# A change to a kernel

A Trainium2 kernel in raw Bass. Each change is traced through the code before it is run; then its result is given, and at the end why.

## The inputs

The reference program's inputs, by name, type and shape:

~~~text
x: float32 [8, 256, 128]
ctx_1024: float32 [8, 256, 128]
mask_BxS2_bf1: bool [8, 256]
L0_xattn_w_q: float32 [128, 128]
L0_xattn_w_k: float32 [128, 128]
L0_xattn_w_v: float32 [128, 128]
L0_xattn_w_o: float32 [128, 128]
L0_ffn_w_gate: int32 [384, 128]
L0_ffn_w_up: int32 [384, 128]
L0_ffn_w_down: int32 [128, 384]
~~~

## The kernel

This version passes the check below. Parts that the changes do not touch are left out, as marked.

~~~python
from contextlib import ExitStack
import concourse.bass as bass
from concourse import mybir
F32 = mybir.dt.float32
BF16 = mybir.dt.bfloat16
I32 = mybir.dt.int32
U8 = mybir.dt.uint8
ALU = mybir.AluOpType
ACT = mybir.ActivationFunctionType
AX = mybir.AxisListType
P = 128
HEADS = 16
DK = 8
PARTS = 3
PRODUCTS = 6
Q_GROUPS = ((2, 1, 3), (1, 4, 2), (0, 1, 1))
K_GROUPS = ((0, 1, 3), (3, 2, 2), (4, 1, 1))
SPREAD = DK * PRODUCTS
MASK_ROW = SPREAD
SHIFT_ROW = MASK_ROW + 1
MAX_ROWS = MASK_ROW + 1
ROWS = SHIFT_ROW + 2
HALF_ROWS = 64
RING = 16
LANES = 4
QUADS = HEADS // LANES
VCOLS = 32
V_RING = 4
WEIGHT_SCALE = 1.0 / 127.0
EPS = 1e-5
ONES_PAIR = 1.0 + 0x3F80 / 2.0**23
def build(nc, x, ctxT, mask, wkq_in, wvo_in, wff_in, out):
    _, B, TT, D = x.shape
    S = TT * P
    HALF = HEADS // 2
    CH = 3
    LAST = B - 1
    SCALE = float(DK) ** -0.5
    with ExitStack() as ctx:
        def sb(name, shape, dt):
            return ctx.enter_context(nc.sbuf_tensor(name, shape, dt))
        def bank(name):
            return ctx.enter_context(nc.psum_tensor(name, [P, 512], F32))
        def sem(name):
            return ctx.enter_context(nc.semaphore(name))
        score_bank = [bank(f"score_bank{i}") for i in range(2)]
        max_bank = [bank(f"max_bank{i}") for i in range(2)]
        pv_bank, post_bank, ffn_bank, prep_bank = (bank(f"{n}_bank") for n in ("pv", "post", "ffn", "prep"))
        k_rows = [nc.dram_tensor(f"k_rows{b}", [SPREAD, HEADS * S], BF16, kind="Internal") for b in range(B)]
        q_rows = [nc.dram_tensor(f"q_rows{b}", [SPREAD, HEADS * S], BF16, kind="Internal") for b in range(B)]
        ident = sb("ident", [P, P], F32)
        ident_bf = sb("ident_bf", [P, P], BF16)
        minus_half = sb("minus_half", [P, B * TT], F32)
        wkq = sb("wkq", [P, 2, D], F32)
        wvo = sb("wvo", [P, 2, D], F32)
        wff_int = sb("wff_int", [P, CH * 3, P], I32)
        wff = sb("wff", [P, CH * 3, P], F32)
        mask_u8 = sb("mask_u8", [B, S], U8)
        mask_f = sb("mask_f", [B, S], F32)
        mask_bias = sb("mask_bias", [B, S], BF16)
        x_all = sb("x_all", [P, B, TT, D], F32)
        ctx_all = sb("ctx_all", [P, B, S], F32)
        x1 = sb("x1", [P, B, TT, D], F32)
        y = sb("y", [P, B, TT, D], F32)
        q_ops = [sb(f"q_ops{i}", [P, HEADS, S], BF16) for i in range(2)]
        k_ops = [sb(f"k_ops{i}", [P, HEADS, S], BF16) for i in range(2)]
        v_ops = [sb(f"v_ops{i}", [P, TT, HEADS // 2, 2, VCOLS], F32) for i in range(V_RING)]
        kq_f = sb("kq_f", [P, 2 * S], F32)
        kq_rest = sb("kq_rest", [P, 2 * S], F32)
        kq_parts = sb("kq_parts", [P, 2, PARTS, 2 * S], BF16)
        stats1 = sb("stats1", [P, B, TT, 6], F32)
        moments1 = sb("moments1", [P, B, TT, 2], F32)
        var1 = sb("var1", [P, B * TT], F32)
        rstd1 = sb("rstd1", [P, B * TT], F32)
        xn1 = sb("xn1", [P, TT, D], F32)
        xn1_t = sb("xn1_t", [P, S], F32)
        stats2 = sb("stats2", [P, TT, 6], F32)
        moments2 = sb("moments2", [P, TT, 2], F32)
        var2 = sb("var2", [P, TT], F32)
        rstd2 = sb("rstd2", [P, TT], F32)
        xn2 = sb("xn2", [P, TT, D], F32)
        xn2_t = sb("xn2_t", [P, S], F32)
        neg_max = sb("neg_max", [P, 2, TT, HEADS], F32)
        max_parts = sb("max_parts", [P, 2, TT, 2, HALF], BF16)
        max_t = [sb(f"max_t{g}", [2 * HALF, S], BF16) for g in range(2)]
        probs = sb("probs", [P, RING, TT, S], F32)
        pv_t = sb("pv_t", [P, 2, S], F32)
        recip = sb("recip", [P, 4 * LANES, 2], F32)
        attn = sb("attn", [P, TT, 2, LANES, 2, DK], F32)
        attn_t = sb("attn_t", [P, S], F32)
        tanh = sb("tanh", [P, 2, S], F32)
        gated = sb("gated", [P, 2, S], F32)
        hidden = sb("hidden", [P, 2, CH, S], F32)
        x_in = [sem(f"x_in{i}") for i in range(3)]
        ctx_in = [sem(f"ctx_in{i}") for i in range(4)]
        wkq_loaded, wvo_loaded, wff_loaded, mask_loaded = (sem(f"{w}_loaded") for w in ("wkq", "wvo", "wff", "mask"))
        k_bounced = [sem(f"k_bounced{b}") for b in range(B)]
        q_bounced = [sem(f"q_bounced{b}") for b in range(B)]
        k_spread = [sem(f"k_spread{b}") for b in range(B)]
        q_spread = [sem(f"q_spread{b}") for b in range(B)]
# ... lines 101 to 106 left out
        v_zero23, v_filled23 = sem("v_zero23"), sem("v_filled23")
# ... lines 108 to 118 left out
        xn1_t_ready, xn2_t_ready, attn_t_ready = sem("xn1_t_ready"), sem("xn2_t_ready"), sem("attn_t_ready")
        v_ready, max_t_ready, tanh_ready = sem("v_ready"), sem("max_t_ready"), sem("tanh_ready")
        max_done = sem("max_done")
        stats1_done, moments1_done, var1_done = sem("stats1_done"), sem("moments1_done"), sem("var1_done")
# ... lines 123 to 133 left out
        def rows(ops, b, n):
            first = HALF_ROWS * (b % 2)
            return ops[(b // 2) % 2][first:first + n]
        def x_wait(eng, b):
            eng.wait_ge(x_in[min(b, 2)], 16)
        def ctx_wait(eng, b):
            eng.wait_ge(ctx_in[(0, 1, 2, 2, 3, 3, 3, 3)[b]], 16)
        def from_dram(eng, b, side):
            dram, ops, wrote, landed = ((q_rows, q_ops, q_bounced, q_spread), (k_rows, k_ops, k_bounced, k_spread))[side]
            eng.wait_ge(wrote[b], 16 * PARTS)
            if b >= 4:
                eng.wait_ge(scores_ready, HEADS * (b - 3))
            eng.dma_start(rows(ops, b, SPREAD).rearrange("r h s -> r (h s)"), dram[b].ap()).then_inc(landed[b], 16)
        def half_from_dram(eng, side, g):
            dram, ops, landed = ((q_rows, q_ops, q_half), (k_rows, k_ops, k_half))[side]
            eng.dma_start(rows(ops, 0, SPREAD)[:, HALF * g:HALF * (g + 1)].rearrange("r h s -> r (h s)"),
                          dram[0].ap()[:, HALF * S * g:HALF * S * (g + 1)]).then_inc(landed[g], 16)
        def spread_mask(eng, b):
            first = HALF_ROWS * (b % 2) + MASK_ROW
            eng.dma_start(k_ops[(b // 2) % 2][first:first + 1],
                          mask_bias[b:b + 1, :].rearrange("o (n s) -> o n s", n=1).broadcast_to([1, HEADS, S]))\
                .then_inc(k_spread[b], 16)
        @block.sync
        def _(sp):
            def to_dram(b, side, part):
                dram, groups, landed = ((q_rows, Q_GROUPS, q_bounced), (k_rows, K_GROUPS, k_bounced))[side]
                first, stride, n = groups[part]
                of = kq_parts[:, b % 2, part, S * (1 - side):S * (2 - side)]
                to = dram[b].ap()
                row = HEADS * S
                sp.dma_start(bass.AP(to.tensor, first * DK * row, [(S, P), (stride * DK * row, n), (1, S)]),
                             bass.AP(of.tensor, of.offset, [of.ap[0], (0, n), of.ap[1]])).then_inc(landed[b], 16)
            def spread_shift(b, g):
                first = HALF_ROWS * (b % 2) + SHIFT_ROW
                sp.wait_ge(max_t_ready, 2 * b + g + 1)
                sp.dma_start(q_ops[(b // 2) % 2][first:first + 2, HALF * g:HALF * (g + 1)], max_t[g][:, :])\
                    .then_inc(shift_spread[b][g], 16)
            def store(b):
                sp.wait_ge(y_done, b + 1)
                sp.dma_start(out[:, b], y[:, b]).then_inc(stored, 16)
# ... lines 174 to 196 left out
            from_dram(sp, 1, 1)
            spread_mask(sp, 1)
            from_dram(sp, 1, 0)
            sp.dma_start(wff_int[:, :, :], wff_in).then_inc(wff_loaded, 16)
            spread_shift(0, 0)
            sp.dma_start(ctx_all[:, 4:B], ctxT[:, 4:B]).then_inc(ctx_in[3], 16)
            for b in range(B):
                spread_shift(b, 1)
                if b + 2 < B:
                    for side in (1, 0):
                        for part, done in enumerate((part1_done, part2_done, part3_done)):
                            sp.wait_ge(done, b + 1)
                            to_dram(b + 2, side, part)
                if b >= 3:
                    store(b - 3)
                if b + 2 < B:
                    if b == 0:
                        sp.wait_ge(k_filled[1], 1)
                        sp.wait_ge(q_filled[1], 1)
                    from_dram(sp, b + 2, 1)
                    spread_mask(sp, b + 2)
                    from_dram(sp, b + 2, 0)
                if b + 1 < B:
                    spread_shift(b + 1, 0)
            for b in range(B - 3, LAST):
                store(b)
            for t in range(TT):
                sp.wait_ge(y_done, B + t)
                sp.dma_start(out[:, LAST, t], y[:, LAST, t]).then_inc(stored, 16)
            sp.wait_ge(stored, 16 * (B + 1))
        @block.tensor
        def _(pe):
            def scores(b, k, t):
                n = HEADS * b + k
                if t == 0:
                    if k % HALF == 0:
                        pe.wait_ge(shift_spread[b][k // HALF], 16)
                    if n >= 2:
                        pe.wait_ge(probs_ready, n - 1)
                mm = pe.matmul(score_bank[k % 2][:, t * S:(t + 1) * S], rows(k_ops, b, ROWS)[:, k, t * P:(t + 1) * P],
                               rows(q_ops, b, ROWS)[:, k, :], start=True, stop=True)
                if t == TT - 1:
                    mm.then_inc(scores_ready, 1)
            def max_scores(b, k, t):
                n = HEADS * b + k
                if t == 0:
                    if b == 0 and k % HALF == 0:
                        pe.wait_ge(k_spread[0], 16)
                        pe.wait_ge(k_half[k // HALF], 16)
                        pe.wait_ge(q_half[k // HALF], 16)
                    elif k == 0:
                        pe.wait_ge(k_spread[b], 32)
                        pe.wait_ge(q_spread[b], 16)
                    if n >= 2:
                        pe.wait_ge(max_done, n - 1)
                mm = pe.matmul(max_bank[k % 2][:, t * S:(t + 1) * S],
                               rows(q_ops, b, MAX_ROWS)[:, k, t * P:(t + 1) * P],
                               rows(k_ops, b, MAX_ROWS)[:, k, :], start=True, stop=True)
                if t == TT - 1:
                    mm.then_inc(max_scores_ready, 1)
            def turn_xn1(b, to):
                pe.wait_ge(xn1_done, b + 1)
                for t in range(TT):
                    mm = pe.transpose(to[:, t * P:(t + 1) * P], xn1[:, t], ident[:, :])
                mm.then_inc(xn1_turned, 1)
            def project_k(b, to):
                ctx_wait(pe, b)
                return pe.matmul(to, wkq[:, 0], ctx_all[:, b], start=True, stop=True)
            def project_q(b, to):
                pe.wait_ge(xn1_t_ready, b + 1)
                return pe.matmul(to, wkq[:, 1], xn1_t[:, :], start=True, stop=True)
            def project_v(b, to):
                for t in range(TT):
                    mm = pe.matmul(to[:, t * P:(t + 1) * P], ctx_all[:, b, t * P:(t + 1) * P], wvo[:, 0],
                                   start=True, stop=True)
                mm.then_inc(v_proj, 1)
            def turn_max(b, g, to):
                pe.wait_ge(max_part2, 2 * b + g + 1)
                turned = to[:, :].bitcast(BF16)
                for t in range(TT):
                    mm = pe.transpose(turned[0:2 * HALF, t * P:(t + 1) * P],
                                      max_parts[:, g, t].rearrange("p i h -> p (i h)"), ident_bf[:, :])
                mm.then_inc(max_turned, 1)
            def times_v(b, quad, to):
                pe.wait_ge(probs_ready, HEADS * b + LANES * (quad + 1))
                if quad == 0:
                    pe.wait_ge(v_ready, b + 1)
                    if b:
                        pe.wait_ge(pv_copied, b)
                g, s = quad // 2, quad % 2
                for t in range(TT):
                    for lane in range(LANES):
                        mm = pe.matmul(to[VCOLS * lane:VCOLS * (lane + 1), g * S:(g + 1) * S],
                                       v_ops[b % V_RING][:, t, LANES * g + lane, s],
                                       probs[:, (LANES * quad + lane) % RING, t],
                                       start=t == 0 and (quad == 0 or (b == LAST and quad == 2)),
                                       stop=t == TT - 1 and (quad == QUADS - 1 or (b == LAST and quad == 1)),
                                       skip_group_check=True)
                mm.then_inc(pv_done, 1)
            def turn_pv(b):
                pe.wait_ge(pv_copied, b + 1)
                if b == 0:
                    pe.wait_ge(max_t_ready, 1)
                else:
                    pe.wait_ge(xn2_t_ready, b)
                for t in range(TT):
                    for g in range(2):
                        n = 2 * t + g
                        mm = pe.transpose(post_bank[:, n * P:(n + 1) * P], pv_t[:, g, t * P:(t + 1) * P], ident[:, :])
                mm.then_inc(pv_turned, 1)
            def turn_pv_half(b, g):
                pe.wait_ge(pv_copied, b + g + 1)
                if g == 0:
                    pe.wait_ge(xn2_t_ready, b)
                else:
                    pe.wait_ge(attn_done, b + 1)
                for t in range(TT):
                    n = 2 * t + g
                    mm = pe.transpose(post_bank[:, n * P:(n + 1) * P], pv_t[:, g, t * P:(t + 1) * P], ident[:, :])
                mm.then_inc(pv_turned, 1)
            def turn_attn(b):
                pe.wait_ge(attn_done, b + (1 if b < LAST else 2))
                for t in range(TT):
                    mm = pe.transpose(post_bank[:, t * P:(t + 1) * P],
                                      attn[:, t].rearrange("p g l s d -> p (g l s d)"), ident[:, :])
                mm.then_inc(attn_turned, 1)
            def project_attn(b):
                pe.wait_ge(attn_t_ready, b + 1)
                for t in range(TT):
                    mm = pe.matmul(post_bank[:, t * P:(t + 1) * P], attn_t[:, t * P:(t + 1) * P], wvo[:, 1],
                                   start=True, stop=True)
                mm.then_inc(attn_proj, 1)
            def turn_xn2(b):
                pe.wait_ge(xn2_done, b + 1)
                for t in range(TT):
                    mm = pe.transpose(post_bank[:, t * P:(t + 1) * P], xn2[:, t], ident[:, :])
                mm.then_inc(xn2_turned, 1)
            def project_gate(b, c, to):
                pe.wait_ge(xn2_t_ready, b + 1)
                return pe.matmul(to[:, 0:S], wff[:, 2 * c], xn2_t[:, :], start=True, stop=True)
            def project_up(b, c, to):
                pe.matmul(to[:, S:2 * S], wff[:, 2 * c + 1], xn2_t[:, :], start=True, stop=True).then_inc(gate_up, 1)
            def project_gate_up(b, c, to):
                project_gate(b, c, to)
                project_up(b, c, to)
            def project_down(b, t, to):
                pe.wait_ge(hidden_done, CH * (b + 1))
                for c in range(CH):
                    mm = pe.matmul(to[:, t * P:(t + 1) * P], hidden[:, b % 2, c, t * P:(t + 1) * P], wff[:, 2 * CH + c],
                                   start=c == 0, stop=c == CH - 1)
                if t == TT - 1:
                    mm.then_inc(down_done, 1)
            def project_down_by_chunk(b, to):
                for c in range(CH):
                    pe.wait_ge(hidden_done, CH * b + c + 1)
                    for t in range(TT):
                        mm = pe.matmul(to[t][:, 0:P], hidden[:, b % 2, c, t * P:(t + 1) * P], wff[:, 2 * CH + c],
                                       start=c == 0, stop=c == CH - 1)
                        if c == CH - 1:
                            mm.then_inc(down_done, 1)
            def both(b, k):
                for n in (k, k + 1):
                    for t in range(TT):
                        scores(b, n, t)
                        if b < LAST:
                            max_scores(b + 1, n, t)
            def keep_warm(n, to):
                for _ in range(n):
                    pe.matmul(to[:, 0:P], ident_bf[:, :], ident_bf[:, :], start=True, stop=True)
            def max_head(b, k):
                for t in range(TT):
                    max_scores(b, k, t)
            pe.wait_ge(ident_ready, 2)
            keep_warm(18, pv_bank)
            pe.wait_ge(wkq_loaded, 16)
            project_k(0, score_bank[0][:, 0:S]).then_inc(k_proj, 1)
            project_k(1, max_bank[0][:, 0:S]).then_inc(k_proj, 1)
            keep_warm(16, pv_bank)
            turn_xn1(0, score_bank[1])
            keep_warm(6, pv_bank)
            project_q(0, ffn_bank[:, 0:S]).then_inc(q_proj, 1)
            pe.wait_ge(wvo_loaded, 16)
            project_v(0, post_bank)
            turn_xn1(1, prep_bank)
            keep_warm(6, pv_bank)
            project_q(1, score_bank[1][:, 0:S]).then_inc(q_proj, 1)
            pe.wait_ge(v_ready, 1)
            project_v(1, post_bank)
            keep_warm(40, pv_bank)
            pe.wait_ge(k_rest, 2)
            for k in range(HEADS):
                max_head(0, k)
                keep_warm(4, pv_bank)
                if k == 3:
                    turn_xn1(2, prep_bank)
                if k == 6:
                    pe.wait_ge(xn1_t_ready, 3)
                    project_k(2, prep_bank[:, 0:S])
                    project_q(2, prep_bank[:, S:2 * S]).then_inc(kq_proj, 1)
                if k == 9:
                    pe.wait_ge(v_ready, 2)
                    turn_max(0, 0, post_bank)
                if k == 11:
                    pe.wait_ge(kq_copied, 1)
                    turn_xn1(3, prep_bank)
                if k == 14:
                    pe.wait_ge(xn1_t_ready, 4)
                    project_k(3, prep_bank[:, 0:S])
                    project_q(3, prep_bank[:, S:2 * S]).then_inc(kq_proj, 1)
            pe.wait_ge(q_rest, 2)
            for b in range(LAST):
                prep = b < B - 4
                both(b, 0)
                if b == 0:
                    keep_warm(8, post_bank)
                if b >= 2:
                    turn_xn2(b - 2)
                if b == 0:
                    pe.wait_ge(kq_copied, 2)
                elif b + 2 < B:
                    pe.wait_ge(v_ready, b + 3)
                else:
                    pe.wait_ge(max_t_ready, 2 * b + 1)
                turn_max(b, 1, prep_bank)
                if b >= 1:
                    times_v(b - 1, 3, pv_bank)
                both(b, 2)
                if b == 0:
                    keep_warm(4, post_bank)
                    pe.wait_ge(max_t_ready, 2)
                    project_v(2, prep_bank)
                elif prep:
                    pe.wait_ge(max_t_ready, 2 * b + 2)
                    turn_xn1(b + 4, prep_bank)
                if b >= 3:
                    project_down(b - 3, 0, ffn_bank)
                    project_down(b - 3, 1, ffn_bank)
                both(b, 4)
                if b == 0:
                    keep_warm(4, post_bank)
                    pe.wait_ge(v_ready, 3)
                    turn_xn1(4, prep_bank)
                if b >= 1:
                    turn_pv(b - 1)
                if b >= 2:
                    if b >= 3:
                        pe.wait_ge(y_done, b - 2)
                    else:
                        pe.wait_ge(wff_ready, 1)
                    project_gate_up(b - 2, 0, ffn_bank)
                both(b, 6)
                if prep:
                    pe.wait_ge(xn1_t_ready, b + 5)
                    project_k(b + 4, prep_bank[:, 0:S])
                    project_q(b + 4, prep_bank[:, S:2 * S]).then_inc(kq_proj, 1)
                if b >= 1:
                    turn_attn(b - 1)
                both(b, 8)
                times_v(b, 0, pv_bank)
                if prep:
                    pe.wait_ge(kq_copied, b + 3)
                else:
                    pe.wait_ge(max_t_ready, 2 * b + 2)
                turn_max(b + 1, 0, prep_bank)
                if b >= 1:
                    project_attn(b - 1)
                both(b, 10)
                if b == 0:
                    keep_warm(8, post_bank)
                if b >= 2:
                    pe.wait_ge(hidden_done, CH * (b - 2) + 1)
                    project_gate_up(b - 2, 1, ffn_bank)
                both(b, 12)
                times_v(b, 1, pv_bank)
                if b + 3 < B:
                    pe.wait_ge(max_t_ready, 2 * b + 3)
                    project_v(b + 3, prep_bank)
                both(b, 14)
                if b >= 2:
                    pe.wait_ge(hidden_done, CH * (b - 2) + 2)
                    project_gate_up(b - 2, 2, ffn_bank)
                times_v(b, 2, pv_bank)
            b = LAST
            both(b, 0)
            turn_xn2(b - 2)
            pe.wait_ge(max_t_ready, 2 * b + 1)
            turn_max(b, 1, prep_bank)
            times_v(b - 1, 3, pv_bank)
            both(b, 2)
            turn_pv(b - 1)
            project_down(b - 3, 0, ffn_bank)
            project_down(b - 3, 1, ffn_bank)
            both(b, 4)
            turn_attn(b - 1)
            pe.wait_ge(max_done, HEADS * B)
            project_gate_up(b - 2, 0, max_bank[0])
            both(b, 6)
            project_attn(b - 1)
            project_gate_up(b - 2, 1, max_bank[1])
            both(b, 8)
            times_v(b, 0, pv_bank)
            pe.wait_ge(y_done, b - 2)
            project_gate_up(b - 2, 2, ffn_bank)
            both(b, 10)
            turn_xn2(b - 1)
            times_v(b, 1, pv_bank)
            both(b, 12)
            times_v(b, 2, prep_bank)
            both(b, 14)
            turn_pv_half(b, 0)
            pe.wait_ge(hidden_done, CH * (b - 2) + 1)
            project_gate_up(b - 1, 0, max_bank[0])
            times_v(b, 3, prep_bank)
            pe.wait_ge(hidden_done, CH * (b - 2) + 2)
            project_gate_up(b - 1, 1, max_bank[1])
            turn_pv_half(b, 1)
            pe.wait_ge(hidden_done, CH * (b - 2) + 3)
            project_gate_up(b - 1, 2, ffn_bank)
            turn_attn(b)
            project_down(b - 2, 0, pv_bank)
            project_attn(b)
            project_down(b - 2, 1, pv_bank)
            project_down(b - 1, 0, prep_bank)
            turn_xn2(b)
            project_down(b - 1, 1, prep_bank)
            pe.wait_ge(probs_ready, HEADS * B)
            project_gate(b, 0, score_bank[0]).then_inc(gate_last, 1)
            project_up(b, 0, score_bank[1])
            project_gate(b, 1, max_bank[0]).then_inc(gate_last, 1)
            project_up(b, 1, max_bank[1])
            project_gate(b, 2, ffn_bank).then_inc(gate_last, 1)
            project_up(b, 2, post_bank)
            pe.wait_ge(y_done, b - 1)
            project_down_by_chunk(b, (pv_bank, score_bank[0]))
        @block.scalar
        def _(act):
            def exp(b, k):
                n = HEADS * b + k
                if k % LANES == 0 and n >= RING:
                    act.wait_ge(pv_done, n // LANES - RING // LANES + 1)
                act.wait_ge(scores_ready, n + 1)
                act.activation(probs[:, k % RING].rearrange("p t s -> p (t s)"), score_bank[k % 2][:, :], ACT.Exp,
                               scale=SCALE).then_inc(probs_ready, 1)
            def copy_max_t(b, g, of):
                act.wait_ge(max_turned, 2 * b + g + 1)
                if b:
                    act.wait_ge(shift_spread[b - 1][g], 16)
                act.activation(max_t[g][:, :], of[:, :].bitcast(BF16)[0:2 * HALF, 0:S], ACT.Copy)\
                    .then_inc(max_t_ready, 1)
            def copy_pv(b):
                act.wait_ge(pv_done, QUADS * (b + 1))
                if b:
                    act.wait_ge(pv_turned, b)
                act.activation(pv_t[:, :, :].rearrange("p g s -> p (g s)"), pv_bank[:, :], ACT.Copy)\
                    .then_inc(pv_copied, 1)
            def copy_pv_half(b, g, of):
                act.wait_ge(pv_done, QUADS * b + 2 * (g + 1))
                act.wait_ge(pv_turned, b)
                act.activation(pv_t[:, g], of[:, g * S:(g + 1) * S], ACT.Copy).then_inc(pv_copied, 1)
            def copy_attn_t(b):
                act.wait_ge(attn_turned, b + 1)
                if b:
                    act.wait_ge(attn_proj, b)
                act.activation(attn_t[:, :], post_bank[:, 0:S], ACT.Copy).then_inc(attn_t_ready, 1)
            def copy_xn1_t(b, of):
                act.wait_ge(xn1_turned, b + 1)
                if b:
                    if b <= 2:
                        act.wait_ge(q_proj, b)
                    else:
                        act.wait_ge(kq_proj, b - 2)
                act.activation(xn1_t[:, :], of[:, 0:S], ACT.Copy).then_inc(xn1_t_ready, 1)
            def copy_xn2_t(b):
                act.wait_ge(xn2_turned, b + 1)
                if b:
                    act.wait_ge(gate_up, CH * b)
                act.activation(xn2_t[:, :], post_bank[:, 0:S], ACT.Copy).then_inc(xn2_t_ready, 1)
            def copy_kq(b):
                act.wait_ge(kq_proj, b - 1)
                if b > 2:
                    act.wait_ge(rest_done, b - 2)
                act.activation(kq_f[:, :], prep_bank[:, :], ACT.Copy).then_inc(kq_copied, 1)
            def part1(b, part, proj, of, lo, done):
                act.wait_ge(proj, b + 1)
                act.activation(kq_parts[:, b, part, lo:lo + S], of, ACT.Copy).then_inc(done, 1)
            def place_v(b, of):
                act.wait_ge(v_proj, b + 1)
                if b < 2:
                    act.wait_ge(v_filled, b + 1)
                elif b < V_RING:
                    act.wait_ge(v_filled23, b - 1)
                else:
                    act.wait_ge(pv_done, QUADS * (b - V_RING + 1))
                to = v_ops[b % V_RING][:, :, :, :, :]
                act.activation(bass.AP(to.tensor, to.offset, [to.ap[0], (2 * VCOLS, TT * HEADS // 2), (VCOLS + DK, 2),
                                                              (1, DK)]),
                               of[:, 0:TT * D].rearrange("p (n s d) -> p n s d", s=2, d=DK), ACT.Copy)\
                    .then_inc(v_ready, 1)
            def fill_v(i):
                to = v_ops[i][:, :, :, :, :]
                act.activation(to.rearrange("p t n s c -> p (t n s c)"),
                               ident[:, 0:1].broadcast_to([P, TT * HEADS * VCOLS]), ACT.Copy, scale=0.0)\
                    .then_inc(v_zero23, 1)
                act.wait_ge(v_zero23, i - 1)
                act.activation(bass.AP(to.tensor, to.offset + 2 * DK, [to.ap[0], (2 * VCOLS, TT * HEADS // 2),
                                                                       (VCOLS + 1, 2)]),
                               ident[:, 0:1].rearrange("p (a b) -> p a b", a=1).broadcast_to([P, TT * HEADS // 2, 2]),
                               ACT.Copy, bias=1.0, scale=0.0).then_inc(v_filled23, 1)
            def gate_tanh(b, c, of):
                n = CH * b + c
                act.wait_ge(gate_up, n + 1)
                if n >= 2:
                    act.wait_ge(gated_done, n - 1)
                act.activation(tanh[:, n % 2], of[:, 0:S], ACT.Tanh, scale=0.5 * WEIGHT_SCALE).then_inc(tanh_ready, 1)
            def last_gate_tanh(c, of):
                n = CH * LAST + c
                act.wait_ge(gate_last, c + 1)
                act.wait_ge(gated_done, n - 1)
                act.activation(tanh[:, n % 2], of[:, 0:S], ACT.Tanh, scale=0.5 * WEIGHT_SCALE).then_inc(tanh_ready, 1)
            act.dma_start(wkq[:, :, :], wkq_in).then_inc(wkq_loaded, 16)
            act.dma_start(wvo[:, :, :], wvo_in).then_inc(wvo_loaded, 16)
            act.dma_start(mask_u8[:, :], mask).then_inc(mask_loaded, 16)
            act.wait_ge(ident_ready, 1)
            act.activation(tanh[:, 0, 0:1], ident[:, 0:1], ACT.Exp).then_inc(table_loaded, 1)
            act.activation(k_ops[1][:, :, :].rearrange("p h s -> p (h s)").bitcast(F32),
                           ident[:, 0:1].broadcast_to([P, HEADS * S // 2]), ACT.Copy, bias=ONES_PAIR, scale=0.0)\
                .then_inc(k_filled[1], 1)
            part1(0, 0, k_proj, score_bank[0][:, 0:S], 0, k_part1)
            part1(0, 1, k_rest, kq_rest[:, 0:S], 0, k_part2)
            part1(1, 0, k_proj, max_bank[0][:, 0:S], 0, k_part1)
            copy_xn1_t(0, score_bank[1])
            part1(0, 0, q_proj, ffn_bank[:, 0:S], S, q_part1)
            part1(1, 1, k_rest, kq_f[:, 0:S], 0, k_part2)
            part1(0, 1, q_rest, kq_rest[:, S:2 * S], S, q_part2)
            act.wait_ge(mask_ready, 1)
            act.wait_ge(k_filled[0], 1)
            spread_mask(act, 0)
            act.wait_ge(k_bounced[0], 16 * PARTS)
            for g in range(2):
                half_from_dram(act, 1, g)
            place_v(0, post_bank)
            copy_xn1_t(1, prep_bank)
            part1(1, 0, q_proj, score_bank[1][:, 0:S], S, q_part1)
            part1(1, 1, q_rest, kq_f[:, S:2 * S], S, q_part2)
            place_v(1, post_bank)
            fill_v(2)
            fill_v(3)
            copy_xn1_t(2, prep_bank)
            copy_kq(2)
            copy_max_t(0, 0, post_bank)
            copy_xn1_t(3, prep_bank)
            act.wait_ge(wff_loaded, 16)
            act.activation(wff[:, :, :], wff_int[:, :, :], ACT.Copy).then_inc(wff_ready, 1)
            copy_kq(3)
            for b in range(LAST):
                exp(b, 0)
                exp(b, 1)
                if b >= 2:
                    copy_xn2_t(b - 2)
                copy_max_t(b, 1, prep_bank)
                exp(b, 2)
                exp(b, 3)
                if b >= 1:
                    copy_pv(b - 1)
                else:
                    place_v(2, prep_bank)
                exp(b, 4)
                exp(b, 5)
                if b < B - 4:
                    copy_xn1_t(b + 4, prep_bank)
                if b >= 2:
                    gate_tanh(b - 2, 0, ffn_bank)
                exp(b, 6)
                exp(b, 7)
                if b < B - 4:
                    copy_kq(b + 4)
                if b >= 1:
                    copy_attn_t(b - 1)
                exp(b, 8)
                exp(b, 9)
                copy_max_t(b + 1, 0, prep_bank)
                exp(b, 10)
                exp(b, 11)
                if b >= 2:
                    gate_tanh(b - 2, 1, ffn_bank)
                exp(b, 12)
                exp(b, 13)
                if b + 3 < B:
                    place_v(b + 3, prep_bank)
                exp(b, 14)
                exp(b, 15)
                if b >= 2:
                    gate_tanh(b - 2, 2, ffn_bank)
            b = LAST
            exp(b, 0)
            exp(b, 1)
            copy_xn2_t(b - 2)
            copy_max_t(b, 1, prep_bank)
            copy_pv(b - 1)
            for k in range(2, 6):
                exp(b, k)
            copy_attn_t(b - 1)
            gate_tanh(b - 2, 0, max_bank[0])
            exp(b, 6)
            exp(b, 7)
            gate_tanh(b - 2, 1, max_bank[1])
            exp(b, 8)
            exp(b, 9)
            gate_tanh(b - 2, 2, ffn_bank)
            exp(b, 10)
            exp(b, 11)
            copy_xn2_t(b - 1)
            exp(b, 12)
            exp(b, 13)
            copy_pv_half(b, 0, pv_bank)
            exp(b, 14)
            exp(b, 15)
            gate_tanh(b - 1, 0, max_bank[0])
            copy_pv_half(b, 1, prep_bank)
            gate_tanh(b - 1, 1, max_bank[1])
            copy_attn_t(b)
            gate_tanh(b - 1, 2, ffn_bank)
            copy_xn2_t(b)
            last_gate_tanh(0, score_bank[0])
            last_gate_tanh(1, max_bank[0])
            last_gate_tanh(2, ffn_bank)
        @block.vector
        def _(dve):
            def head_max(b, k):
                dve.wait_ge(max_scores_ready, HEADS * b + k + 1)
                dve.tensor_reduce(neg_max[:, b % 2, :, k], max_bank[k % 2][:, :].rearrange("p (t s) -> p t s", t=TT),
                                  AX.X, ALU.max, negate=True).then_inc(max_done, 1)
            def parts_of_max(b, g):
                of = neg_max[:, b % 2, :, HALF * g:HALF * (g + 1)]
                dve.wait_ge(max_done, HEADS * b + HALF * (g + 1))
                dve.tensor_copy(max_parts[:, g, :, 0], of).then_inc(max_part1, 1)
                dve.wait_ge(max_part1, 2 * b + g + 1)
                dve.tensor_tensor(max_parts[:, g, :, 1], of, max_parts[:, g, :, 0], ALU.subtract)\
                    .then_inc(max_part2, 1)
            def stats_of_x(b):
                x_wait(dve, b)
                for t in range(TT):
                    ins = dve.bn_stats(stats1[:, b, t], x_all[:, b, t])
                ins.then_inc(stats1_done, 1)
            def moments_of_x(b):
                dve.wait_ge(stats1_done, b + 1)
                for t in range(TT):
                    ins = dve.bn_aggr(moments1[:, b, t], stats1[:, b, t])
                ins.then_inc(moments1_done, 1)
            def eps_of_x(b):
                dve.wait_ge(moments1_done, b + 1)
                dve.tensor_scalar(var1[:, TT * b:TT * (b + 1)], moments1[:, b, :, 1], EPS, None, ALU.add)\
                    .then_inc(var1_done, 1)
            def normalise_x(b):
                dve.wait_ge(rstd1_done, b + 1)
                if b:
                    dve.wait_ge(xn1_turned, b)
                for t in range(TT):
                    n = TT * b + t
                    ins = dve.tensor_scalar(xn1[:, t], x_all[:, b, t], moments1[:, b, t, 0:1], rstd1[:, n:n + 1],
                                            ALU.subtract, ALU.mult)
                ins.then_inc(xn1_done, 1)
            def rest(b, part1, of, to, lo, done):
                dve.wait_ge(part1, b + 1)
                dve.tensor_tensor(to[:, lo:lo + S], of, kq_parts[:, b, 0, lo:lo + S], ALU.subtract).then_inc(done, 1)
            def part3(part2, lo, done):
                dve.wait_ge(part2, 1)
                dve.tensor_tensor(kq_parts[:, 0, 2, lo:lo + S], kq_rest[:, lo:lo + S], kq_parts[:, 0, 1, lo:lo + S],
                                  ALU.subtract).then_inc(done, 1)
            def reciprocals(b):
                dve.wait_ge(pv_turned, b + 1)
                turned = post_bank[:, :].rearrange("p (n c) -> p n c", c=VCOLS)
                dve.reciprocal(recip[:, :, :], turned[:, :, 2 * DK:2 * DK + 2]).then_inc(recip_done, 1)
            def normalise(b):
                dve.wait_ge(recip_done, b + 1)
                turned = post_bank[:, :].rearrange("p (n c) -> p n c", c=VCOLS)
                n = 2 * TT * LANES
                dve.tensor_tensor(attn[:, :, :, :, :, :].rearrange("p t g l s d -> p (t g l) s d"),
                                  turned[:, :, 0:2 * DK].rearrange("p n (s d) -> p n s d", s=2),
                                  recip[:, :, :].rearrange("p n (s o) -> p n s o", o=1).broadcast_to([P, n, 2, DK]),
                                  ALU.mult).then_inc(attn_done, 1)
            def reciprocals_of_half(b, g):
                dve.wait_ge(pv_turned, b + g + 1)
                turned = post_bank[:, :].rearrange("p (t g l c) -> p t g l c", t=TT, g=2, l=LANES)
                dve.reciprocal(recip[:, :, :].rearrange("p (t g l) s -> p t g l s", t=TT, g=2)[:, :, g],
                               turned[:, :, g, :, 2 * DK:2 * DK + 2]).then_inc(recip_done, 1)
            def normalise_half(b, g):
                dve.wait_ge(recip_done, b + g + 1)
                turned = post_bank[:, :].rearrange("p (t g l c) -> p t g l c", t=TT, g=2, l=LANES)
                scale = recip[:, :, :].rearrange("p (t g l) (s o) -> p t g l s o", t=TT, g=2, o=1)
                for t in range(TT):
                    ins = dve.tensor_tensor(attn[:, t, g], turned[:, t, g, :, 0:2 * DK].rearrange("p l (s d) -> p l s d", s=2),
                                            scale[:, t, g].broadcast_to([P, LANES, 2, DK]), ALU.mult)
                ins.then_inc(attn_done, 1)
            def residual(b):
                dve.wait_ge(attn_proj, b + 1)
                dve.tensor_tensor(x1[:, b], post_bank[:, 0:TT * D].rearrange("p (t d) -> p t d", t=TT), x_all[:, b],
                                  ALU.add).then_inc(x1_done, 1)
            def stats_of_x1(b):
                dve.wait_ge(x1_done, b + 1)
                for t in range(TT):
                    ins = dve.bn_stats(stats2[:, t], x1[:, b, t])
                ins.then_inc(stats2_done, 1)
            def moments_of_x1(b):
                dve.wait_ge(stats2_done, b + 1)
                if b:
                    dve.wait_ge(xn2_done, b)
                for t in range(TT):
                    ins = dve.bn_aggr(moments2[:, t], stats2[:, t])
                ins.then_inc(moments2_done, 1)
            def eps_of_x1(b):
                dve.wait_ge(moments2_done, b + 1)
                dve.tensor_scalar(var2[:, :], moments2[:, :, 1], EPS, None, ALU.add).then_inc(var2_done, 1)
            def hide(b, c, of):
                n = CH * b + c
                dve.wait_ge(tanh_ready, n + 1)
                dve.scalar_tensor_tensor(out=gated[:, n % 2], in0=tanh[:, n % 2], scalar=1.0, in1=of[:, 0:S],
                                         op0=ALU.add, op1=ALU.mult).then_inc(gated_done, 1)
                dve.wait_ge(gated_done, n + 1)
                dve.tensor_tensor(hidden[:, b % 2, c], of[:, S:2 * S], gated[:, n % 2], ALU.mult).then_inc(hidden_done, 1)
            def hide_last(c, gate, up):
                n = CH * LAST + c
                dve.wait_ge(tanh_ready, n + 1)
                dve.scalar_tensor_tensor(out=gated[:, n % 2], in0=tanh[:, n % 2], scalar=1.0, in1=gate[:, 0:S],
                                         op0=ALU.add, op1=ALU.mult).then_inc(gated_done, 1)
                dve.wait_ge(gated_done, n + 1)
                dve.wait_ge(gate_up, n + 1)
                dve.tensor_tensor(hidden[:, LAST % 2, c], up[:, S:2 * S], gated[:, n % 2], ALU.mult)\
                    .then_inc(hidden_done, 1)
            def output(b, of):
                dve.wait_ge(down_done, b + 1)
                dve.scalar_tensor_tensor(out=y[:, b], in0=of[:, 0:TT * D].rearrange("p (t d) -> p t d", t=TT),
                                         scalar=0.5 * WEIGHT_SCALE**3, in1=x1[:, b], op0=ALU.mult, op1=ALU.add)\
                    .then_inc(y_done, 1)
            def normalise_x1(b):
                dve.wait_ge(rstd2_done, b + 1)
                dve.wait_ge(xn2_turned, b)
                for t in range(TT):
                    ins = dve.tensor_scalar(xn2[:, t], x1[:, b, t], moments2[:, t, 0:1], rstd2[:, t:t + 1],
                                            ALU.subtract, ALU.mult)
                ins.then_inc(xn2_done, 1)
            def fill_q(i):
                dve.memset(q_ops[i][:, :, :].rearrange("p h s -> p (h s)").bitcast(F32), ONES_PAIR)\
                    .then_inc(q_filled[i], 1)
# ... lines 841 to 854 left out
            normalise_x(1)
            rest(0, q_part1, ffn_bank[:, 0:S], kq_rest, S, q_rest)
            dve.wait_ge(mask_sub, 1)
            dve.tensor_scalar(mask_bias[:, :], mask_f[:, :], 1e3, None, ALU.mult).then_inc(mask_ready, 1)
# ... lines 859 to 874 left out
            for b in range(LAST):
                head_max(b + 1, 0)
                head_max(b + 1, 1)
                if b >= 3:
                    hide(b - 3, 2, ffn_bank)
                head_max(b + 1, 2)
                head_max(b + 1, 3)
                if b >= 3:
                    output(b - 3, ffn_bank)
                else:
                    stats_of_x(b + 5)
# ... lines 886 to 894 left out
                if b >= 2:
                    hide(b - 2, 0, ffn_bank)
                head_max(b + 1, 8)
                head_max(b + 1, 9)
# ... lines 899 to 908 left out
                if b >= 2:
                    hide(b - 2, 1, ffn_bank)
                head_max(b + 1, 14)
                head_max(b + 1, 15)
            b = LAST
            hide(b - 3, 2, ffn_bank)
            reciprocals(b - 1)
            normalise(b - 1)
            output(b - 3, ffn_bank)
            hide(b - 2, 0, max_bank[0])
            residual(b - 1)
# ... lines 920 to 923 left out
            normalise_x1(b - 1)
            hide(b - 2, 2, ffn_bank)
            reciprocals_of_half(b, 0)
            normalise_half(b, 0)
# ... lines 928 to 934 left out
            eps_of_x1(b)
            hide(b - 1, 2, ffn_bank)
            normalise_x1(b)
            output(b - 2, pv_bank)
            output(b - 1, prep_bank)
            hide_last(0, score_bank[0], score_bank[1])
            hide_last(1, max_bank[0], max_bank[1])
            hide_last(2, ffn_bank, post_bank)
            for t in range(TT):
                dve.wait_ge(down_done, B + t)
# ... lines 945 to 948 left out
        def _(pool):
            def root_of_x(b):
                pool.wait_ge(var1_done, b + 1)
                pool.tensor_tensor(rstd1[:, TT * b:TT * (b + 1)], var1[:, TT * b:TT * (b + 1)],
                                   minus_half[:, TT * b:TT * (b + 1)], ALU.pow).then_inc(rstd1_done, 1)
            def normalise_x(b):
                pool.wait_ge(rstd1_done, b + 1)
                pool.wait_ge(xn1_turned, b)
                for t in range(TT):
                    n = TT * b + t
                    ins = pool.tensor_scalar(xn1[:, t], x_all[:, b, t], moments1[:, b, t, 0:1], rstd1[:, n:n + 1],
                                             ALU.subtract, ALU.mult)
                ins.then_inc(xn1_done, 1)
            def part3_of_1(part2, lo, done):
                pool.wait_ge(part2, 2)
                pool.tensor_tensor(kq_parts[:, 1, 2, lo:lo + S], kq_f[:, lo:lo + S], kq_parts[:, 1, 1, lo:lo + S],
                                   ALU.subtract).then_inc(done, 1)
            def split_kq(b):
                pool.wait_ge(kq_copied, b - 1)
                pool.wait_ge(k_bounced[b - 2], 16 * PARTS)
                pool.wait_ge(q_bounced[b - 2], 16 * PARTS)
                pool.tensor_copy(kq_parts[:, b % 2, 0], kq_f[:, :]).then_inc(part1_done, 1)
                pool.wait_ge(part1_done, b - 1)
                pool.tensor_tensor(kq_rest[:, :], kq_f[:, :], kq_parts[:, b % 2, 0], ALU.subtract)\
                    .then_inc(rest_done, 1)
                pool.wait_ge(rest_done, b - 1)
                pool.tensor_copy(kq_parts[:, b % 2, 1], kq_rest[:, :]).then_inc(part2_done, 1)
            def part3_kq(b):
                pool.wait_ge(part2_done, b - 1)
                pool.tensor_tensor(kq_parts[:, b % 2, 2], kq_rest[:, :], kq_parts[:, b % 2, 1], ALU.subtract)\
                    .then_inc(part3_done, 1)
            def parts_of_max(b, g):
                of = neg_max[:, b % 2, :, HALF * g:HALF * (g + 1)]
                pool.wait_ge(max_done, HEADS * b + HALF * (g + 1))
                pool.tensor_copy(max_parts[:, g, :, 0], of).then_inc(max_part1, 1)
                pool.wait_ge(max_part1, 2 * b + g + 1)
                pool.tensor_tensor(max_parts[:, g, :, 1], of, max_parts[:, g, :, 0], ALU.subtract)\
                    .then_inc(max_part2, 1)
            def root_of_x1(b):
                pool.wait_ge(var2_done, b + 1)
                pool.tensor_tensor(rstd2[:, :], var2[:, :], minus_half[:, 0:TT], ALU.pow).then_inc(rstd2_done, 1)
            def normalise_x1(b):
                pool.wait_ge(rstd2_done, b + 1)
                if b:
                    pool.wait_ge(xn2_turned, b)
                for t in range(TT):
                    ins = pool.tensor_scalar(xn2[:, t], x1[:, b, t], moments2[:, t, 0:1], rstd2[:, t:t + 1],
                                             ALU.subtract, ALU.mult)
                ins.then_inc(xn2_done, 1)
            def fill_v(i):
                to = v_ops[i][:, :, :, :, :]
                pool.memset(to, 0.0).then_inc(v_zero, 1)
                pool.wait_ge(v_zero, i + 1)
                pool.memset(bass.AP(to.tensor, to.offset + 2 * DK, [to.ap[0], (2 * VCOLS, TT * HEADS // 2),
                                                                    (VCOLS + 1, 2)]), 1.0).then_inc(v_filled, 1)
# ... lines 1004 to 1012 left out
            pool.wait_ge(consts_ready, 1)
            fill_v(0)
            fill_v(1)
            root_of_x(0)
            root_of_x(1)
# ... lines 1018 to 1027 left out
            for b in range(LAST):
                if b == 0:
                    split_kq(3)
                    part3_kq(3)
                elif b < B - 4:
                    normalise_x(b + 4)
                parts_of_max(b + 1, 0)
# ... lines 1035 to 1045 left out
INPUTS = ("x", "ctxT", "mask", "w_kq", "w_vo", "w_ff")
def kernel(x, ctx_1024, mask_BxS2_bf1, L0_xattn_w_q, L0_xattn_w_k, L0_xattn_w_v, L0_xattn_w_o, L0_ffn_w_gate,
# ... lines 1048 to 1051 left out
    def by_place(w):
        w = np.asarray(w)
        return w.reshape(HEADS, DK, w.shape[1]).transpose(2, 1, 0).reshape(w.shape[1], HEADS * DK)
    def by_lane(w):
        w = np.asarray(w)
        return w.reshape(-1, 2, 2, LANES, DK).transpose(0, 1, 3, 2, 4).reshape(w.shape)
# ... lines 1058 to 1073 left out
    aps = [nc.dram_tensor(name, arrays[name].shape, mybir.dt.from_np(arrays[name].dtype), kind="ExternalInput").ap()
           for name in INPUTS]
    out = nc.dram_tensor("out", by_row.shape, F32, kind="ExternalOutput").ap()
# ... lines 1077 to 1080 left out
~~~

## The check

Each version is built for the chip and then run in the instruction-level simulator with its race detector on. The run must end, and the outputs must be finite and agree with the reference within bounds. A version can fail by a data race, a semaphore race, a deadlock, NaN or inf, wrong values, a read of memory that it has not written, or a refusal by the build. The simulator fills memory that was never written with NaN and refuses most reads of bytes that still belong to an earlier tile. The race detector takes semaphore waits and drains, with what follows from them, as order. Queue order serves between TensorE's matmuls and transposes, except in the row-tile case below; on another engine it does not order a compute instruction's write after an earlier compute instruction's read, whatever the distance. It also counts as data races, when nothing orders them, two engines on one PSUM bank and 32-partition quadrant, reads included; two matmuls from different row tiles of one tiling mode into one bank and quadrant; and two Pool instructions in which different Q7 cores both read or both write the same 16 partitions, the cores being counted from each operand's start partition. A wait on an engine's compute instruction covers its earlier compute instructions. Most reads of SBUF or PSUM bytes last written under another tensor's name are refused, padding included.

## Change 1, to the kernel above

~~~diff
--- before.py
+++ after.py
@@ -25,7 +25,7 @@
 LANES = 4
 QUADS = HEADS // LANES
 VCOLS = 32
-V_RING = 4
+V_RING = 8
 WEIGHT_SCALE = 1.0 / 127.0
 EPS = 1e-5
 ONES_PAIR = 1.0 + 0x3F80 / 2.0**23
@@ -266,6 +266,7 @@
                 pe.wait_ge(xn1_t_ready, b + 1)
                 return pe.matmul(to, wkq[:, 1], xn1_t[:, :], start=True, stop=True)
             def project_v(b, to):
+                ctx_wait(pe, b)
                 for t in range(TT):
                     mm = pe.matmul(to[:, t * P:(t + 1) * P], ctx_all[:, b, t * P:(t + 1) * P], wvo[:, 0],
                                    start=True, stop=True)
@@ -393,9 +394,15 @@
                     pe.wait_ge(xn1_t_ready, 3)
                     project_k(2, prep_bank[:, 0:S])
                     project_q(2, prep_bank[:, S:2 * S]).then_inc(kq_proj, 1)
+                if k == 5:
+                    pe.wait_ge(v_ready, 2)
+                    project_v(2, post_bank)
                 if k == 9:
-                    pe.wait_ge(v_ready, 2)
+                    pe.wait_ge(v_ready, 3)
                     turn_max(0, 0, post_bank)
+                if k == 13:
+                    pe.wait_ge(max_t_ready, 1)
+                    project_v(3, post_bank)
                 if k == 11:
                     pe.wait_ge(kq_copied, 1)
                     turn_xn1(3, prep_bank)
@@ -408,13 +415,13 @@
                 prep = b < B - 4
                 both(b, 0)
                 if b == 0:
-                    keep_warm(8, post_bank)
+                    keep_warm(8, ffn_bank)
                 if b >= 2:
                     turn_xn2(b - 2)
                 if b == 0:
                     pe.wait_ge(kq_copied, 2)
-                elif b + 2 < B:
-                    pe.wait_ge(v_ready, b + 3)
+                elif b <= 2:
+                    pe.wait_ge(v_ready, 2 * b + 4)
                 else:
                     pe.wait_ge(max_t_ready, 2 * b + 1)
                 turn_max(b, 1, prep_bank)
@@ -422,9 +429,9 @@
                     times_v(b - 1, 3, pv_bank)
                 both(b, 2)
                 if b == 0:
-                    keep_warm(4, post_bank)
+                    keep_warm(4, ffn_bank)
                     pe.wait_ge(max_t_ready, 2)
-                    project_v(2, prep_bank)
+                    project_v(4, prep_bank)
                 elif prep:
                     pe.wait_ge(max_t_ready, 2 * b + 2)
                     turn_xn1(b + 4, prep_bank)
@@ -433,8 +440,8 @@
                     project_down(b - 3, 1, ffn_bank)
                 both(b, 4)
                 if b == 0:
-                    keep_warm(4, post_bank)
-                    pe.wait_ge(v_ready, 3)
+                    keep_warm(4, ffn_bank)
+                    pe.wait_ge(v_ready, 5)
                     turn_xn1(4, prep_bank)
                 if b >= 1:
                     turn_pv(b - 1)
@@ -461,16 +468,17 @@
                 if b >= 1:
                     project_attn(b - 1)
                 both(b, 10)
-                if b == 0:
-                    keep_warm(8, post_bank)
+                if b < 2:
+                    pe.wait_ge(max_t_ready, 2 * b + 3)
+                    project_v(b + 5, prep_bank)
                 if b >= 2:
                     pe.wait_ge(hidden_done, CH * (b - 2) + 1)
                     project_gate_up(b - 2, 1, ffn_bank)
                 both(b, 12)
                 times_v(b, 1, pv_bank)
-                if b + 3 < B:
-                    pe.wait_ge(max_t_ready, 2 * b + 3)
-                    project_v(b + 3, prep_bank)
+                if b == 1:
+                    pe.wait_ge(v_ready, 7)
+                    project_v(7, prep_bank)
                 both(b, 14)
                 if b >= 2:
                     pe.wait_ge(hidden_done, CH * (b - 2) + 2)
@@ -642,12 +650,18 @@
             fill_v(2)
             fill_v(3)
             copy_xn1_t(2, prep_bank)
+            place_v(2, post_bank)
             copy_kq(2)
+            fill_v(4)
             copy_max_t(0, 0, post_bank)
             copy_xn1_t(3, prep_bank)
+            fill_v(5)
+            place_v(3, post_bank)
             act.wait_ge(wff_loaded, 16)
             act.activation(wff[:, :, :], wff_int[:, :, :], ACT.Copy).then_inc(wff_ready, 1)
             copy_kq(3)
+            fill_v(6)
+            fill_v(7)
             for b in range(LAST):
                 exp(b, 0)
                 exp(b, 1)
@@ -659,7 +673,7 @@
                 if b >= 1:
                     copy_pv(b - 1)
                 else:
-                    place_v(2, prep_bank)
+                    place_v(4, prep_bank)
                 exp(b, 4)
                 exp(b, 5)
                 if b < B - 4:
@@ -677,12 +691,14 @@
                 copy_max_t(b + 1, 0, prep_bank)
                 exp(b, 10)
                 exp(b, 11)
+                if b < 2:
+                    place_v(b + 5, prep_bank)
                 if b >= 2:
                     gate_tanh(b - 2, 1, ffn_bank)
                 exp(b, 12)
                 exp(b, 13)
-                if b + 3 < B:
-                    place_v(b + 3, prep_bank)
+                if b == 1:
+                    place_v(7, prep_bank)
                 exp(b, 14)
                 exp(b, 15)
                 if b >= 2:
~~~

### Trace

1. Hunks in diff order.
- `V_RING = 8`: four more `v_ops` buffers. Ring index and the `place_v` branches change.
- `project_v` gains `ctx_wait(pe, b)`: `ctx_in`.
- Prologue on the PE: `project_v(2, post_bank)` at k=5, `turn_max(0, 0)` waits `v_ready` 3, `project_v(3, post_bank)` at k=13.
- PE loop: three `keep_warm` calls go to `ffn_bank` or disappear. The wait before `turn_max(b, 1, prep_bank)` changes. `project_v(4)` at b=0, `project_v(b + 5)` for b<2, `project_v(7)` at b=1, all into `prep_bank`.
- ACT: `place_v(2)`, `place_v(3)` and `fill_v(4..7)` in the prologue. `place_v(4)`, `(b + 5)`, `(7)` in the loop.

2. Space. S=256 and D=128 follow from the shapes and the two-tile use, and B=8 from the eight-entry `ctx_in` table. One `v_ops` buffer is 2·8·2·32·4 = 4096 bytes per partition, so growth is 16 KiB. The large items are: `v_ops` 32 KiB, `probs` 32, `q_ops` and `k_ops` 32, `x_all`, `ctx_all`, `x1`, `y` 32, weights about 11, the kq buffers 10, `hidden` 6, the rest about 17. The total is near 172 KiB. The Trainium skill's SBUF page gives about 208 KiB usable, so it fits.

3. Fill counts. Does `fill_v` written for 2 and 3 count correctly to 7? `act.wait_ge(v_zero23, i - 1)` asks for 1,2,3,4,5,6 for i=2..7, and each call adds one, in order 2,3,4,5,6,7. `place_v(b)` takes `elif b < V_RING`, waiting `v_filled23` ≥ b−1: 1,2 for b=2,3 and 3,4,5,6 for b=4..7. Each is met by the fill of that same buffer. `fill_v(3)` precedes `place_v(3)`, and `fill_v(7)` precedes the loop. Zero, ones and projection writes are each ordered by a wait. The operands are ACT writes to SBUF from `ident`, as for i=2.

4. Is the lost `pv_done` wait in `place_v` needed? Buffer b is now written once for b=0..7 and never reused, so `times_v` of an older batch cannot touch it. The `probs` ring has its own wait in `exp`.

5. Projection order. `v_proj` increments come from `project_v` 0,1,2,3,4,5,6,7 in PE order, and the ACT calls `place_v` in the same order. Each wait `v_proj` ≥ b+1 therefore names the intended one.

6. Post bank in the prologue.
- k=5: `pe.wait_ge(v_ready, 2)` means `place_v(1)` has read the bank.
- k=9: `v_ready` 3 means `place_v(2)` has read it.
- k=13: `max_t_ready` 1 means `copy_max_t(0, 0)` has read it.
- After that `place_v(3)` reads it, with no direct PE wait. The next PE write could have been `keep_warm` at b=0, but those calls moved or went. The next is `turn_pv(0)` in b=1, after `pe.wait_ge(pv_copied, b + 1)` = 1. `copy_pv(0)` comes later than `place_v(3)` on the ACT, so that wait covers the read.

7. Prologue deadlock. ACT order: `copy_xn1_t(2)` (PE k=3), `place_v(2)` (k=5), `copy_kq(2)` (k=6), `fill_v(4)`, `copy_max_t(0, 0)` (k=9), `copy_xn1_t(3)` (k=11), `fill_v(5)`, `place_v(3)` (k=13), the wff copy, `copy_kq(3)` (k=14). PE waits: k=6 needs `xn1_t_ready` 3, issued before `place_v(2)`; k=9 needs `place_v(2)`; k=11 needs `copy_kq(2)`; k=13 needs `copy_max_t(0, 0)`; k=14 needs `copy_xn1_t(3)`, earlier than `place_v(3)`. Every wait points at something earlier in the interleaving. Where the first `parts_of_max` sits is left out, but `turn_max(0, 0)` remains at k=9.

8. `ffn_bank` as the warm target. It was written by `project_q(0, ffn_bank...)` and read by ACT `part1(0, 0, q_proj...)` and DVE `rest(0, q_part1, ffn_bank...)`. Could a warm matmul collide with that DVE read? `pe.wait_ge(q_rest, 2)` stands before the loop. `rest` on batch 0 increments `q_rest`, and it waited on the ACT's `q_part1`. Both readers are done. The first FFN data enters at b=2 behind these matmuls in PE order.

9. `prep_bank` at b=0. `kq_copied` 2 frees it after `copy_kq(3)`. `turn_max(0, 1)`, then `max_t_ready` 2, `project_v(4)`, then `v_ready` 5 (places 0..4, exactly five), `turn_xn1(4)`, `xn1_t_ready` 5, projections of batch 4, `kq_copied` 3, `turn_max(1, 0)`, `max_t_ready` 3, `project_v(5)`. Each overwrite follows a wait on the last reader.

10. b=1: the wait is `v_ready` 2·1+4 = 6, which is `place_v(5)`. Then `turn_max(1, 1)`, `max_t_ready` 4, `turn_xn1(5)`, `xn1_t_ready` 6, `kq_copied` 4, `turn_max(2, 0)`, `max_t_ready` 5, `project_v(6)`, `v_ready` 7, `project_v(7)`. At b=2 the wait is 8, after `place_v(7)`. At b=3 the branch is `max_t_ready` 7, and the last reader is `copy_max_t(3, 0)`, the seventh copy. b=4 asks 9, likewise right. b=6 asks 13, matching `copy_max_t(6, 0)`.

11. Loop deadlock. At b=0 the ACT runs exp 10, 11, then `place_v(5)`. The PE issues `project_v(5)` after `both(0, 10)` and before `both(0, 12)`, needing only `copy_max_t(1, 0)`, which precedes exp 10. At b=1, `both(1, 12)` needs exp up to 11, and `times_v(1, 1)` needs `probs_ready` 24. Then `v_ready` 7 needs `place_v(6)`, which stands before exp 12. `place_v(7)` after exp 13 needs `project_v(7)`, issued before `both(1, 14)`. No cycle.

12. Context reads. `project_v(2)` at k=5 now precedes `project_k(2)`, whose `ctx_wait` formerly covered it. The added `ctx_wait(pe, b)` closes this with `ctx_in[2]`. `project_v(4)` needs `ctx_in[3]`: SP issues it after `spread_shift(0, 0)`, which waits `max_t_ready` 1, already reached at k=13. The issue of `ctx_in[2]` is in left-out lines, but k=6 waited on it before the change, with only max scores between.

13. Do other orders hang on the removed waits? `max_parts` is rewritten after `max_done` counts that follow the PE's `turn_max`. `xn1_t` is guarded by `kq_proj`, `pv_bank` by `pv_copied`, `score_bank` by `probs_ready`. `times_v(b)` waits `v_ready` ≥ b+1, which earlier placement only meets sooner.

14. No fault turned up. The riskiest new access is `project_v(3, post_bank)`, whose ACT read has no matching `v_ready` wait before the bank's reuse. It is closed by `pe.wait_ge(pv_copied, b + 1)` in `turn_pv`. The remaining doubt is in left-out prologue lines. The forecast is a pass.

Verdict before the run: it passes the check (chance of passing: 90 in 100).

### Result

The version passed the check.

## Why change 1 passed

A near version failed with a data race:

~~~text
PsumBankConflict: PSUM bank conflict (core 0): PE WRITE(post_bank) and the earlier Activation READ(post_bank) both use PSUM bank 5, partitions 0-31, and nothing orders them: the earlier instruction is Activation instruction #34 and engine PE is only synchronized with Activation instructions through #31.
Prior Instruction I-2044 : ACT Activation wait:S[v_filled23]>=2 out=[dt.float32@v_ops3_set:[[1024, 128], [64, 16], [40, 2], [1, 8]]] in=[dt.float32@post_bank_set:[[512, 128], [1, 256]], 0, 1, 0] func=ActivationFunctionType.Copy  update:S[v_ready]++1
[cut]
~~~

From that version to this one:

~~~diff
--- before.py
+++ after.py
@@ -416,5 +416,5 @@
                 both(b, 0)
                 if b == 0:
-                    keep_warm(8, post_bank)
+                    keep_warm(8, ffn_bank)
                 if b >= 2:
                     turn_xn2(b - 2)
@@ -430,5 +430,5 @@
                 both(b, 2)
                 if b == 0:
-                    keep_warm(4, post_bank)
+                    keep_warm(4, ffn_bank)
                     pe.wait_ge(max_t_ready, 2)
                     project_v(4, prep_bank)
@@ -441,5 +441,5 @@
                 both(b, 4)
                 if b == 0:
-                    keep_warm(4, post_bank)
+                    keep_warm(4, ffn_bank)
                     pe.wait_ge(v_ready, 5)
                     turn_xn1(4, prep_bank)
~~~

The tight spot is `post_bank` after `project_v(3, post_bank)`. ACT reads it in `place_v(3, post_bank)`, which follows `copy_xn1_t(3, prep_bank)` and the two activations of `fill_v(5)`. On entering the loop, the PE's latest ACT progress is `pe.wait_ge(xn1_t_ready, 4)`, which is `copy_xn1_t(3)`. In `both(0, 0)`, n is 0 and 1, so no `probs_ready` wait applies.

The near version then issued `keep_warm(8, post_bank)`. The message's ACT instruction #34 writes `v_ops3_set` from `post_bank` under `v_filled23` >= 2, which is `place_v(3)`. "Through #31" fits `copy_xn1_t(3)`, three activations earlier.

The passing line is `keep_warm(8, ffn_bank)`. The old ACT and DVE readers of `ffn_bank` are done by `pe.wait_ge(q_rest, 2)`. The other two retargeted calls come later than `pe.wait_ge(kq_copied, 2)`. `copy_kq(3)` follows `place_v(3)` on ACT, so that wait already covers the read. The same wait protects `turn_pv(0)`.

The deciding rule, that nothing may leave two engines unordered on one bank and quadrant, is in the message and in the Trainium skill's PSUM page.

On a chip. No chip run of this version is shown, and a pass in the simulator leaves that open.

The trace in hindsight. Steps 6 and 8 decided it: the warm matmuls left `post_bank`, and `ffn_bank` was free behind `q_rest` 2.

Step 14, "no matching `v_ready` wait before the bank's reuse", and step 6, "with no direct PE wait", are false. `pe.wait_ge(v_ready, 5)` at b=0 covers `place_v(3)` before `turn_pv(0)`, and `kq_copied` 2 covers it sooner. `pv_copied` is sufficient but is not the first cover.

Step 1, "three `keep_warm` calls go to `ffn_bank` or disappear": four change; three move and one goes. Step 12, "with only max scores between": `keep_warm(4, pv_bank)` also lies there.

Steps 7 and 12 rested partly on left-out lines; the pass settles those doubts for the simulator only.

To carry over. When a projection and its ACT read are moved late into a prologue, check each filler matmul that follows for its target bank, and count which ACT instruction the PE's last wait really reaches.
